# A change to a kernel

A Trainium2 kernel in raw Bass. Each change is traced through the code before it is run; then its result is given, and at the end why.

## The inputs

From the reference program:

~~~python
kernel_name = 'mk_xattn_ffn_d2_seqx_r8_260b86'
~~~

The reference program's inputs, by name, type and shape:

~~~text
x: float32 [4, 256, 256]
ctx_1024: float32 [4, 256, 128]
L0_xattn_in_proj_w: float32 [256, 128]
L0_xattn_conv_w: float32 [256, 4]
L0_xattn_conv_b: float32 [256]
L0_xattn_x_proj_w: float32 [40, 256]
L0_xattn_dt_proj_w: float32 [256, 8]
L0_xattn_dt_proj_b: float32 [256]
L0_xattn_A_log: float32 [256, 16]
L0_xattn_D: float32 [256]
L0_ffn_Wr: float32 [256, 8]
L0_ffn_Wg: float32 [8, 256, 176]
L0_ffn_Wu: float32 [8, 256, 176]
L0_ffn_Wd: float32 [8, 176, 256]
L0_ffn_Sg: float32 [256, 704]
L0_ffn_Su: float32 [256, 704]
L0_ffn_Sd: float32 [704, 256]
L0_ffn_Wsg: float32 [256, 1]
L1_xattn_Wq: float32 [256, 2048]
L1_xattn_Wk: float32 [128, 2048]
L1_xattn_Wv: float32 [128, 2048]
L1_xattn_Wo: float32 [2048, 256]
L1_xattn_gq: float32 [128]
L1_xattn_gk: float32 [128]
L1_ffn_Wg: float32 [16, 256]
L1_ffn_W1: float32 [16, 176, 256]
L1_ffn_W3: float32 [16, 176, 256]
L1_ffn_W2: float32 [16, 256, 176]
L1_ffn_Ws1: float32 [352, 256]
L1_ffn_Ws3: float32 [352, 256]
L1_ffn_Ws2: float32 [256, 352]
~~~

## The kernel

This version passes the check below. Parts that the changes do not touch are left out, as marked.

~~~python
from contextlib import ExitStack
import concourse.bass as bass
from concourse import mybir
P = 128
F32 = mybir.dt.float32
F32R = mybir.dt.float32r
BF16 = mybir.dt.bfloat16
ALU = mybir.AluOpType
ACT = mybir.ActivationFunctionType
AX_X = mybir.AxisListType.X
B, L, DM = 4, 256, 256
T = B * L
NT = T // P
KD = DM // P
HALF = T // 2
TPH = HALF // P
CD = 128
EPS = 1e-5
DI, DS, DC, DR = 256, 16, 4, 8
G = DI // P
LP = L + DC - 1
NBC = 2 * DS
FE = 176
H, HD = 16, 128
HP = 2
NPAIR = H // HP
PC_CONV, PC_CB, PC_DTB, PC_D, PC_A = 0, DC, DC + 1, DC + 2, DC + 3
PC_XP = PC_A + DS
PC_N = PC_XP + 3 * NBC + DR
# ... lines 30 to 45 left out
def keep_warm(pe, sh, n, count):
    for _ in range(count):
        pe.matmul(sh.bank(n), sh.zeros[:, 0:P], sh.zeros[:, :], start=True, stop=True, skip_group_check=True)
def product3(pe, out, a, b, first, last):
    pe.matmul(out, a[0], b[0], start=first, stop=False, skip_group_check=True)
    pe.matmul(out, a[0], b[1], start=False, stop=False, skip_group_check=True)
    return pe.matmul(out, a[1], b[0], start=False, stop=last, skip_group_check=True)
def mixer_block(nc, sh, d, after):
    with ExitStack() as ctx:
        def sb(name, shape, dt=F32):
            return ctx.enter_context(nc.sbuf_tensor("m_" + name, shape, dt))
        def sem(name):
# ... lines 58 to 67 stand in the diff
        mv = sb("mv", [P, NT, 2])
        vare = sb("vare", [P, NT])
        rstd = sb("rstd", [P, NT])
        nmr = sb("nmr", [P, NT])
        rows = sb("rows", [NBC, 2, HALF])
        bc_hi = sb("bc_hi", [3 * NBC, 2, HALF], BF16)
        bc_r = sb("bc_r", [3 * NBC, 2, HALF])
        bc3 = sb("bc3", [3 * NBC, 2, HALF], BF16)
        dt_lo = sb("dt_lo", [DR + 1, 2, HALF])
        an = sb("an", [P, G, DS])
        ae = sb("ae", [P, G, DS])
        dgd = sb("dgd", [P, G, P])
# ... lines 80 to 85 stand in the diff
        b_all = sb("b_all", [P, DS, HALF])
        dbu = sb("dbu", [P, DBU_RING, G, HALF])
        hst = sb("hst", [P, HST_RING, G * HALF])
# ... lines 89 to 96 stand in the diff
        pads, xin, conv_step, u_ready, bc_psum, pre, pre_kept = (
            sem(n) for n in ("pads", "xin", "conv_step", "u_ready", "bc_psum", "pre", "pre_kept"))
        dt_ready, rows_ready, bc_hi_s, bc_step = (
            sem(n) for n in ("dt_ready", "rows_ready", "bc_hi_done", "bc_step"))
        ln_step, ln_rstd, z_ready = (sem(n) for n in ("ln_step", "ln_rstd", "z_ready"))
        sp_abs, sp_exp, sp_ln, delta_step = (sem(n) for n in ("sp_abs", "sp_exp", "sp_ln", "delta_step"))
        a_exp, a_ready, dg_ready = (sem(n) for n in ("a_exp", "a_ready", "dg_ready"))
# ... lines 104 to 110 stand in the diff
        STEPS = 2 * DS
        def da_banks(k):
            return sh.banks(4 + 2 * (k % 2), 2)
        def pre_banks(h):
            return sh.banks(6 if h == 0 else 0, 2)
        def xz_bank(h):
            return bank(4 + h)
        C_BANK, Y = bank(0), sh.banks(2, 2)
        def turned_bank(b):
            return bank(4 + b)
# ... lines 121 to 130 stand in the diff
                    sp.dma_start(d["b_rows"][h], rows[0:DS, h, :]).then_inc(rows_out[h], 16)
                    sp.wait_ge(rows_out[h], 16)
                    for q in range(BQ):
                        part = slice(q * DS // BQ, (q + 1) * DS // BQ)
                        if h == 1:
                            sp.wait_ge(dbu_ready, (q + 1) * DS // BQ)
                        sp.dma_start(b_all[:, part, :],
                                     d["b_rows"][h:h + 1, part, :].to_broadcast([P, DS // BQ, HALF])).then_inc(b_in[q], 16)
            @block.tensor
# ... lines 140 to 153 stand in the diff
                def steps_in(h):
                    pe.wait_ge(dt_ready, h + 1)
                    for g in range(G):
                        mm = pe.matmul(pre_banks(h)[:, g * HALF:(g + 1) * HALF], w_dt[:, g * P:(g + 1) * P],
                                       dt_lo[:, h, :], start=True, stop=True)
                    mm.then_inc(pre, 1)
                def skip(h):
                    for g in range(G):
                        mm = pe.matmul(Y[:, g * HALF:(g + 1) * HALF], dgd[:, g, :], u[:, h, g, :],
                                       start=True, stop=False, skip_group_check=True)
                    return mm
                def c_rows(k):
                    pe.matmul(C_BANK, sel[:, k % DS, :], bc3[:, k // DS, :], start=True, stop=True).then_inc(c_psum, 1)
                def added(k):
                    pe.wait_ge(hc_ready, k + 1)
                    for g in range(G):
                        mm = pe.matmul(Y[:, g * HALF:(g + 1) * HALF], ident[:, :], hc[:, k % 2, g, :],
                                       start=False, stop=False, skip_group_check=True)
                    mm.then_inc(y_added, 1)
                def turned(b):
                    h = b // 2
                    for lc in range(2):
                        for g in range(G):
# ... lines 177 to 192 stand in the diff
                for k in range(STEPS):
                    if k + 1 == DS:
                        pe.wait_ge(bc_step, BC_ALL(1))
                    pe.wait_ge(hc_ready, k + 1)
                    if k + 1 < STEPS:
                        c_rows(k + 1)
                    if k == DS:
                        pe.wait_ge(y_kept, 1)
                        skip(1)
                    added(k)
                for b in range(B):
                    pe.wait_ge(yz_ready, b // 2 + 1)
                    turned(b)
            @block.scalar
            def _(act):
                act.dma_start(chan[:, :, :], d["chan"]).then_inc(chan_in, 16)
# ... lines 209 to 219 stand in the diff
                def b_and_c(h):
                    act.activation(rows[:, h, :], xz_bank(h)[0:NBC, :], ACT.Copy).then_inc(rows_ready, 1)
                    act.activation(bc_hi[:, h, :], xz_bank(h)[0:3 * NBC, :], ACT.Copy).then_inc(bc_hi_s, 1)
                    act.wait_ge(bc_hi_s, 2 * h + 1)
                    act.activation(bc3[0:NBC, h, :], bc_hi[0:NBC, h, :], ACT.Copy).then_inc(bc_hi_s, 1)
                def decays(k):
                    h, n = k // DS, k % DS
                    if k >= 2:
                        act.wait_ge(scanned, k - 1)
                    for g in range(G):
                        ins = act.activation(
                            da_banks(k)[:, g * HALF:(g + 1) * HALF].rearrange("p (b l) -> p b l", b=2)[:, :, 1:L],
                            delta[:, h, g, :].rearrange("p (b l) -> p b l", b=2)[:, :, 1:L], ACT.Exp,
                            scale=an[:, g, n:n + 1])
                    ins.then_inc(da_ready, 1)
                act.wait_ge(ctx_in[0], 32)
# ... lines 236 to 246 stand in the diff
                act.wait_ge(sp_abs, 1)
                act.activation(sp_e[:, 0, :], sp_e[:, 0, :], ACT.Exp, scale=-1.0).then_inc(sp_exp, 1)
                act.activation(ae[:, :, :], chan[:, :, PC_A:PC_A + DS], ACT.Exp).then_inc(a_exp, 1)
                low_rank(1)
                act.wait_ge(delta_step, SP_W(0))
                act.activation(delta[:, 0, :, :], sp_w[:, 0, :].rearrange("p (g t) -> p g t", g=G), ACT.Ln).then_inc(sp_ln, 1)
                b_and_c(1)
                act.wait_ge(pre, 2)
                act.activation(sp_x[:, :], pre_banks(1), ACT.Copy).then_inc(pre_kept, 1)
                act.wait_ge(a_ready, 1)
                act.wait_ge(pads, DA_ZERO)
                act.wait_ge(delta_step, DELTA(0))
                for k in range(STEPS):
# ... lines 260 to 272 stand in the diff
                        act.wait_ge(y_added, DS)
                        act.activation(y_first[:, :, :], Y.rearrange("p (g t) -> p g t", g=G), ACT.Copy).then_inc(y_kept, 1)
                act.preload_act_table_set("silu_and_others")
                act.wait_ge(ln_step, LN_SHIFT)
                for h in range(2):
                    for t in range(TPH * h, TPH * h + TPH):
                        ins = act.activation(zs[:, t, :], x[:, t, :], ACT.Silu, bias=nmr[:, t:t + 1], scale=rstd[:, t:t + 1])
                    ins.then_inc(z_ready, 1)
            @block.gpsimd
# ... lines 282 to 289 stand in the diff
                        pool.wait_ge(delta_step, DU(h))
                    if n % (DS // BQ) == 0:
                        pool.wait_ge(b_in[n * BQ // DS], 16 * h + 16)
                    if k >= DBU_RING:
# ... lines 294 to 328 stand in the diff
                    dve.wait_ge(sp_exp, h + 1)
                    dve.tensor_scalar(sp_w[:, h, :], sp_e[:, h, :], 1.0, None, ALU.add).then_inc(delta_step, 1)
                def t_part(h):
                    dve.wait_ge(delta_step, SP_W(h))
                    dve.scalar_tensor_tensor(sp_e[:, h, :], sp_w[:, h, :], -1.0, sp_e[:, h, :],
                                             ALU.add, ALU.subtract).then_inc(delta_step, 1)
                def r_part(h):
                    dve.wait_ge(delta_step, SP_T(h))
                    dve.scalar_tensor_tensor(sp_r[:, h, :], pre_banks(0) if h == 0 else sp_x[:, :], 0.0, sp_e[:, h, :],
                                             ALU.max, ALU.subtract).then_inc(delta_step, 1)
                def delta_part(h):
                    dve.wait_ge(delta_step, SP_R(h))
                    dve.wait_ge(sp_ln, h + 1)
                    v = delta[:, h, :, :].rearrange("p g t -> p (g t)")
# ... lines 343 to 349 stand in the diff
                    dve.wait_ge(dbu_ready, k + 1)
                    if k >= HST_RING:
                        dve.wait_ge(hc_ready, k - HST_RING + 1)
                    dve.tensor_tensor_scan(hst[:, k % HST_RING, :], da_banks(k), dbu[:, k % DBU_RING, :, :].rearrange("p g t -> p (g t)"),
                                           0.0, ALU.mult, ALU.add).then_inc(scanned, 1)
                def weighted(k):
                    dve.wait_ge(scanned, k + 1)
                    dve.wait_ge(c_psum, k + 1)
                    if k >= 2:
                        dve.wait_ge(y_added, k - 1)
                    dve.tensor_tensor(hc[:, k % 2, :, :], hst[:, k % HST_RING, :].rearrange("p (g t) -> p g t", g=G),
                                      C_BANK.unsqueeze(1).to_broadcast([P, G, HALF]), ALU.mult).then_inc(hc_ready, 1)
                def gated_out(h):
# ... lines 363 to 366 left out
                    dve.wait_ge(z_ready, h + 1)
                    for g in range(G):
                        y = y_first[:, g, :] if h == 0 else Y[:, g * HALF:(g + 1) * HALF]
                        z = zs[:, TPH * h:TPH * h + TPH, :].rearrange("p (b g) l -> p b g l", g=G)[:, :, g, :]
                        ins = dve.tensor_tensor(yz[:, g, h * HALF:(h + 1) * HALF].rearrange("p (b l) -> p b l", b=2),
                                                y.rearrange("p (b l) -> p b l", b=2), z, ALU.mult)
                    ins.then_inc(yz_ready, 1)
                def residual(b):
                    dve.wait_ge(yT, b + 1)
# ... lines 376 to 397 stand in the diff
                dve.wait_ge(a_exp, 1)
# ... lines 399 to 418 stand in the diff
                    residual(b)
                    if b == 1:
                        dve.wait_ge(x_new, 2)
                        norm_statistics(dve, sh, after, 0)
class NormSems:
    def __init__(self, sem, routed):
        self.step, self.var, self.rstd, self.normed, self.turned, self.hi, self.lo = (
            sem(n) for n in ("step", "var", "rstd", "normed", "turned", "hi", "lo"))
        if routed:
            self.full = sem("full")
def norm_statistics(dve, sh, s, h):
    tiles = range(h * TPH, (h + 1) * TPH)
    for t in tiles:
        dve.bn_stats(sh.st[:, t, :], sh.x[:, t, :]).then_inc(s.step, 1)
    for n, t in enumerate(tiles):
        dve.wait_ge(s.step, 2 * TPH * h + n + 1)
        dve.bn_aggr(sh.mv[:, t, :], sh.st[:, t, :]).then_inc(s.step, 1)
    dve.wait_ge(s.step, 2 * TPH * (h + 1))
    dve.tensor_scalar(sh.vare[:, h * TPH:(h + 1) * TPH], sh.mv[:, h * TPH:(h + 1) * TPH, 1], EPS, None,
                      ALU.add).then_inc(s.var, 1)
def norm_deviation(pool, sh, s, h):
    pool.wait_ge(s.var, h + 1)
    pool.tensor_tensor(sh.rstd[:, h * TPH:(h + 1) * TPH], sh.vare[:, h * TPH:(h + 1) * TPH],
                       sh.mhalf[:, 0:TPH], ALU.pow).then_inc(s.rstd, 1)
def norm_vector(dve, sh, s):
    norm_statistics(dve, sh, s, 1)
    for h in range(2):
        dve.wait_ge(s.rstd, h + 1)
        for t in range(h * TPH, (h + 1) * TPH):
            dve.tensor_scalar(sh.xn[:, t, :], sh.x[:, t, :], sh.mv[:, t, 0:1], sh.rstd[:, t:t + 1],
                              ALU.subtract, ALU.mult).then_inc(s.normed, 1)
def norm_tensor(pe, sh, s):
    keep_warm(pe, sh, 0, 12)
    for h in range(2):
        for k in range(KD):
            for t in range(h * TPH, (h + 1) * TPH):
                pe.wait_ge(s.normed, t + 1)
                mm = pe.transpose(sh.bank(4 + KD * h + k)[:, (t % TPH) * P:(t % TPH + 1) * P],
                                  sh.xn[:, t, k * P:(k + 1) * P], sh.ident[:, :])
            mm.then_inc(s.turned, 1)
def norm_scalar(act, sh, s, full=None):
    for h in range(2):
        tok = slice(h * HALF, (h + 1) * HALF)
        for k in range(KD):
            act.wait_ge(s.turned, KD * h + k + 1)
            act.activation(sh.xT_hi[:, k, tok], sh.bank(4 + KD * h + k), ACT.Copy).then_inc(s.hi, 1)
            if full is not None:
                act.activation(full[:, k, tok], sh.bank(4 + KD * h + k), ACT.Copy).then_inc(s.full, 1)
def norm_lo_vector(dve, sh, s, full=None):
    for h in range(2):
        tok = slice(h * HALF, (h + 1) * HALF)
        for k in range(KD):
            dve.wait_ge(s.hi if full is None else s.full, KD * h + k + 1)
            whole = sh.bank(4 + KD * h + k) if full is None else full[:, k, tok]
            dve.tensor_tensor(sh.xT_lo[:, k, tok], whole, sh.xT_hi[:, k, tok], ALU.subtract).then_inc(s.lo, 1)
# ... lines 474 to 476 left out
def moe_block(nc, sh, tag, s, after, weights, router, scratch, experts, shared, groups, gated, out):
# ... lines 478 to 483 left out
    with ExitStack() as ctx:
        def sb(name, shape, dt=F32):
            return ctx.enter_context(nc.sbuf_tensor(f"{tag}_{name}", shape, dt))
        def sem(name):
            return ctx.enter_context(nc.semaphore(f"{tag}_{name}"))
        bank, ident, x = sh.bank, sh.ident, sh.x
# ... lines 490 to 519 left out
        wr_in, logits, route, ex_ready, cw_ready, cT_psum, cT_ready, cT_out = (
            sem(n) for n in ("wr_in", "logits", "route", "ex_ready", "cw_ready", "cT_psum", "cT_ready", "cT_out"))
        raw_in = [sem(f"raw_in{i}") for i in range(2)]
        comb_in = [sem(f"comb_in{i}") for i in range(2)]
        gu_hi_s, gu_lo_s, dn_hi_s, dn_lo_s = (sem(n) for n in ("gu_hi_done", "gu_lo_done", "dn_hi_done", "dn_lo_done"))
        gate_ps, up_ps, silu_s, su_s, hid_s, h_hi_s, h_lo_s, down_s = (
            sem(n) for n in ("gate_ps", "up_ps", "silu_done", "su_done", "hid_done", "h_hi_done", "h_lo_done", "down_done"))
        shared_ready = sem("shared_ready")
        if gated:
            gw_ready, gate_logit = sem("gw_ready"), sem("gate_logit")
        x_back = sem("x_back")
        if out is not None:
            stored = sem("stored")
# ... lines 533 to 536 left out
        with nc.Block() as block:
            def broadcast(sp, c):
                sp.wait_ge(hid_s, 2 * (c - 2) + 2)
                for a, b, e in segments(c - SC):
                    sp.dma_start(comb[a:b, c % 2, :], scratch[e:e + 1, :].to_broadcast([b - a, T])).then_inc(comb_in[c % 2], 16)
            @block.sync
            def _(sp):
                sp.dma_start(wr[:, :, :], router).then_inc(wr_in, 16)
                for c in range(NC):
                    if c >= 2:
                        sp.wait_ge(dn_lo_s, c - 1)
                    sp.dma_start(raw[:, c % 2, :], weights[c]).then_inc(raw_in[c % 2], 16)
                    if c == 3:
                        sp.wait_ge(cT_ready, 1)
# ... lines 551 to 553 left out
                        sp.wait_ge(cT_out, 16 * NT)
                    if c >= SC:
                        broadcast(sp, c)
                if out is not None:
                    for q in range(NT // 2):
                        sp.wait_ge(x_back, q + 1)
                        sp.dma_start(out.rearrange("(t p) f -> p t f", p=P)[:, 2 * q:2 * q + 2, :],
                                     x[:, 2 * q:2 * q + 2, :]).then_inc(stored, 16)
                    sp.wait_ge(stored, 16 * (NT // 2))
            @block.tensor
            def _(pe):
                norm_tensor(pe, sh, s)
                def gate_up(j, slot, half):
                    tok = slice(half * HALF, (half + 1) * HALF)
                    for what, (dst, done) in enumerate(((gate_bank(half), gate_ps), (up_bank(half), up_ps))):
                        for k in range(KD):
                            w = slice((what * KD + k) * P, (what * KD + k + 1) * P)
                            mm = product3(pe, dst, (gu_hi[:, slot, w], gu_lo[:, slot, w]),
                                          (sh.xT_hi[:, k, tok], sh.xT_lo[:, k, tok]), k == 0, k == KD - 1)
                        mm.then_inc(done, 1)
                def down(slot, hslot, half, first=False):
                    for n in range(TPH):
                        t = half * TPH + n
                        tok = slice(n * P, (n + 1) * P)
                        mm = product3(pe, bank(t // 2)[:, (t % 2) * DM:(t % 2 + 1) * DM],
                                      (h_hi[:, hslot, tok], h_lo[:, hslot, tok]),
                                      (dn_hi[:, slot, :], dn_lo[:, slot, :]), first and t % 2 == 0, False)
                    mm.then_inc(down_s, 1)
# ... lines 582 to 586 left out
                if gated:
                    pe.wait_ge(gw_ready, 2)
                    for h in range(2):
                        tok = slice(h * HALF, (h + 1) * HALF)
                        for k in range(KD):
                            mm = product3(pe, bank(2 + h), (gw_hi[:, k, :], gw_lo[:, k, :]),
                                          (sh.xT_hi[:, k, tok], sh.xT_lo[:, k, tok]), k == 0, k == KD - 1)
                    mm.then_inc(gate_logit, 1)
                gate_up(1, 0, 1)
                pe.wait_ge(wr_in, 16)
                for t in range(NT):
                    pe.wait_ge(s.full, KD * (t // TPH + 1))
                    for k in range(KD):
                        mm = pe.matmul(bank(0)[:, t * experts:(t + 1) * experts], xT[:, k, t * P:(t + 1) * P],
                                       wr[:, k, 0:experts], start=(k == 0), stop=(k == KD - 1))
                mm.then_inc(logits, 1)
                def step(i, q):
# ... lines 604 to 610 left out
                    if first and q == 3:
                        pe.wait_ge(cw_ready, 1)
                        pe.transpose(gate_bank(1)[0:NT * experts, 0:P], cw[:, :, :].rearrange("p t e -> p (t e)"),
                                     ident[:, :]).then_inc(cT_psum, 1)
# ... lines 615 to 632 left out
            def _(act):
                act.wait_ge(raw_in[0], 16)
                act.activation(gu_hi[:, 0, :], raw[:, 0, 0:GU], ACT.Copy).then_inc(gu_hi_s, 1)
# ... lines 636 to 641 left out
                def chunk(c, par, pair, first=False, last=False):
                    for half in range(2):
# ... lines 644 to 650 left out
                        act.activation(sg[:, hs, :], gate_bank(half), ACT.Silu).then_inc(silu_s, 1)
# ... lines 652 to 810 left out
def attention_block(nc, sh, d, s, after):
    with ExitStack() as ctx:
        def sb(name, shape, dt=F32):
            return ctx.enter_context(nc.sbuf_tensor("a_" + name, shape, dt))
        def sem(name):
            return ctx.enter_context(nc.semaphore("a_" + name))
        bank, ident, x = sh.bank, sh.ident, sh.x
# ... lines 818 to 861 left out
        Q, K, V, QT, KT, OUT = (bank(n) for n in (2, 3, 4, 5, 6, 7))
        OT = V
# ... lines 864 to 866 left out
        with nc.Block() as block:
# ... lines 868 to 878 left out
            def _(pe):
                norm_tensor(pe, sh, s)
                def project(n, parts, banks=(Q, K, V)):
                    slot, b = (n // B) % 2, n % B
                    for which in parts:
                        dst = banks[which]
                        base, ks = ((0, KD), (KD, 1), (KD + 1, 1))[which]
                        for tile in range(2):
                            tok = slice(b * L + tile * P, b * L + (tile + 1) * P)
                            for k in range(ks):
                                a = (sh.xT_hi[:, k, tok], sh.xT_lo[:, k, tok]) if which == 0 else (sh.c_hi[:, tok], sh.c_lo[:, tok])
                                w = slice((base + k) * HP * HD, (base + k + 1) * HP * HD)
                                mm = product3(pe, dst[:, tile * HP * HD:(tile + 1) * HP * HD], a,
                                              (w_hi[:, slot, w], w_lo[:, slot, w]), k == 0, k == ks - 1)
                    return mm
                def heads_turned(n):
                    for which, dst in enumerate((QT, KT)):
                        for hh in range(HP):
                            for tile in range(2):
                                mm = pe.transpose(dst[:, hh * L + tile * P:hh * L + (tile + 1) * P],
# ... lines 899 to 901 left out
                def scores(t, n):
                    for hh in range(HP):
                        if not (isinstance(t, int) and t == 0):
                            pe.wait_ge(pT_lo_s, HP * t + (hh + 1 - HP))
                        for tile in range(2):
                            mm = pe.matmul(bank(hh)[:, tile * L:(tile + 1) * L],
# ... lines 908 to 910 left out
                def probabilities_turned(t, n):
                    for hh in range(HP):
                        pe.wait_ge(pn_s, HP * t + hh + 1)
                        for kt in range(2):
                            for tile in range(2):
                                mm = pe.transpose(bank(hh)[:, kt * L + tile * P:kt * L + (tile + 1) * P],
                                                  pn[:, n % 2, 2 * hh + tile, kt * P:(kt + 1) * P], ident[:, :])
                        mm.then_inc(pT_ps, 1)
                def values(n):
                    for hh in range(HP):
                        for kt in range(2):
                            f = slice((kt * HP + hh) * HD, (kt * HP + hh + 1) * HD)
                            tok = slice(kt * L, (kt + 1) * L)
                            mm = product3(pe, OT[:, hh * L:(hh + 1) * L], (v_hi[:, n % 4, f], v_lo[:, n % 4, f]),
                                          (pT_hi[:, n % 2, hh, tok], pT_lo[:, n % 2, hh, tok]), kt == 0, kt == 1)
                    mm.then_inc(o_ps, 1)
                def output(n):
                    slot = (n // B) % 2
                    for tile in range(2):
                        for hh in range(HP):
                            tok = slice(hh * L + tile * P, hh * L + (tile + 1) * P)
                            w = slice(hh * DM, (hh + 1) * DM)
                            mm = product3(pe, OUT[:, tile * DM:(tile + 1) * DM], (oT_hi[:, n % 2, tok], oT_lo[:, n % 2, tok]),
# ... lines 934 to 988 left out
            def _(act):
# ... lines 990 to 1011 left out
                def keys_turned(t, n):
                    act.activation(kT[:, n % 2, :], KT, ACT.Copy, scale=gg[:, :]).then_inc(kT_s, 1)
                def softmax(t, n, hh):
# ... lines 1015 to 1017 left out
                    for tile in range(2):
                        m = 2 * hh + tile
                        ins = act.activation(pe_[:, n % 2, m, :], bank(hh)[:, tile * L:(tile + 1) * L], ACT.Exp,
                                             bias=nmax[:, n % 2, m:m + 1], accum_out=rsum[:, n % 2, m:m + 1])
                    ins.then_inc(exp_s, 1)
                def probabilities(t, n):
                    if not (isinstance(t, int) and t < 2):
                        act.wait_ge(o_ps, t - 1)
                    for hh in range(HP):
                        act.wait_ge(pT_ps, HP * t + hh + 1)
                        act.activation(pT_hi[:, n % 2, hh, :], bank(hh), ACT.Copy).then_inc(pT_hi_s, 1)
                def values_out(t, n):
# ... lines 1030 to 1032 left out
                    act.activation(oT_hi[:, n % 2, :], OT, ACT.Copy).then_inc(oT_hi_s, 1)
# ... lines 1034 to 1040 left out
                def step(i, n):
# ... lines 1042 to 1062 left out
                    if n % B == 0:
# ... lines 1064 to 1067 left out
                        act.activation(w_hi[:, slot, :], raw[:, slot, 0:QKV], ACT.Copy).then_inc(w_hi_s, 1)
                    if n % B == 1:
                        if not (static and t < B):
                            act.wait_ge(out_ps, t - 1)
                        act.activation(o_hi[:, slot, :], raw[:, slot, QKV:WPAIR], ACT.Copy).then_inc(wo_hi_s, 1)
                steps(act, step)
            @block.gpsimd
            def _(pool):
                norm_deviation(pool, sh, s, 1)
                pool.wait_ge(w_hi_s, 1)
                pool.tensor_tensor(w_lo[:, 0, :], raw[:, 0, 0:QKV], w_hi[:, 0, :], ALU.subtract).then_inc(w_lo_s, 1)
                def weights_lo(count, slot):
                    pool.wait_ge(w_hi_s, count)
                    pool.tensor_tensor(w_lo[:, slot, :], raw[:, slot, 0:QKV], w_hi[:, slot, :], ALU.subtract).then_inc(w_lo_s, 1)
# ... lines 1082 to 1085 left out
                def values_lo(t, n):
                    pool.wait_ge(v_s, t + 1)
                    pool.tensor_tensor(v_lo[:, n % 4, :], v[:, n % 2, :], v_hi[:, n % 4, :], ALU.subtract).then_inc(v_lo_s, 1)
                def rms(t, n):
# ... lines 1090 to 1092 left out
                    pool.tensor_tensor(rr[:, n % 2, :], ss[:, n % 2, :], sh.eps[:, :], ALU.add).then_inc(mse_s, 1)
                    pool.wait_ge(mse_s, t + 1)
                    pool.tensor_tensor(rr[:, n % 2, :], rr[:, n % 2, :], sh.mhalf[:, 0:8], ALU.pow).then_inc(rr_s, 1)
# ... lines 1096 to 1113 left out
            def _(dve):
# ... lines 1115 to 1117 left out
                dve.scalar_tensor_tensor(gg[:, :], gq[:, :], HD ** -0.5, gk[:, :], ALU.mult, ALU.mult).then_inc(gg_ready, 1)
                def mean_squares(t, n):
# ... lines 1120 to 1122 left out
                    dve.tensor_reduce(ss[:, n % 2, :], sq[:, n % 2, :].rearrange("p (a f) -> p a f", f=HD), AX_X,
                                      ALU.add).then_inc(ms, 1)
                def normed(t, n):
# ... lines 1126 to 1128 left out
                    dve.tensor_tensor(qkn[:, n % 2, :].rearrange("p (a f) -> p a f", f=HD),
                                      qk_banks(t).rearrange("p (a f) -> p a f", f=HD),
                                      rr[:, n % 2, :].unsqueeze(2).to_broadcast([P, 8, HD]), ALU.mult).then_inc(qkn_s, 1)
# ... lines 1132 to 1147 left out
                def values_out(t, n):
                    dve.wait_ge(oT_hi_s, t + 1)
                    dve.tensor_tensor(oT_lo[:, n % 2, :], OT, oT_hi[:, n % 2, :], ALU.subtract).then_inc(oT_s, 1)
                def residual(t, n):
# ... lines 1152 to 1154 left out
                    dve.tensor_tensor(xs, xs, OUT, ALU.add).then_inc(out_s, 1)
# ... lines 1156 to 1189 left out
def build(nc, d, out, stages=4):
    with ExitStack() as ctx:
        sh = Shared()
        def sb(name, shape, dt=F32):
            return ctx.enter_context(nc.sbuf_tensor(name, shape, dt))
        psum = ctx.enter_context(nc.psum_tensor("psum", [P, 8, 512], F32))
        sh.bank = lambda n: psum[:, n, :]
        sh.banks = lambda n, k: psum[:, n:n + k, :].rearrange("p b n -> p (b n)")
        sh.x = sb("x", [P, NT, DM])
        sh.xn = sb("xn", [P, NT, DM])
        sh.ident = sb("ident", [P, P])
        sh.ctxT = sb("ctxT", [P, T])
        sh.c_hi = sb("c_hi", [P, T], F32R)
        sh.c_lo = sb("c_lo", [P, T], F32R)
        sh.mhalf = sb("mhalf", [P, 8])
        sh.eps = sb("eps", [P, 8])
        sh.zeros = sb("zeros", [P, HALF], BF16)
        sh.st = sb("st", [P, NT, 6])
        sh.mv = sb("mv", [P, NT, 2])
        sh.vare = sb("vare", [P, NT])
        sh.rstd = sb("rstd", [P, NT])
# ... lines 1211 to 1213 left out
        sh.xT_hi = sb("xT_hi", [P, KD, T], F32R)
        sh.xT_lo = sb("xT_lo", [P, KD, T], F32R)
# ... lines 1216 to 1221 left out
        if stages in (1, 3):
            stored = ctx.enter_context(nc.semaphore("stored"))
            with nc.Block() as block:
                @block.sync
                def _(sp):
                    sp.dma_start(out.rearrange("(t p) f -> p t f", p=P), sh.x[:, :, :]).then_inc(stored, 16)
                    sp.wait_ge(stored, 16)
def layout(a):
# ... lines 1230 to 1232 left out
    def channels(v):
        return v.reshape(G, P, -1).transpose(1, 0, 2)
    def moe(gate, up, down, n):
        gate, up = (w.reshape(KD, P, n, P).transpose(2, 1, 0, 3) for w in (gate, up))
        down = down.reshape(n, P, DM)
        return c(np.concatenate([gate.reshape(n, P, -1), up.reshape(n, P, -1), down], axis=2))
    def wide(w, shared):
        return np.concatenate([np.pad(shared, ((0, 0), (0, -shared.shape[1] % P))),
                               w.transpose(1, 0, 2).reshape(DM, -1)], axis=1)
    def tall(w, shared):
        return np.concatenate([np.pad(shared, ((0, -shared.shape[0] % P), (0, 0))), w.reshape(-1, DM)], axis=0)
    m = "L0_xattn_"
    f = "L0_ffn_"
    q = "L1_xattn_"
    e = "L1_ffn_"
    out = {
# ... lines 1249 to 1254 stand in the diff
            a[m + "A_log"]] + [a[m + "x_proj_w"][DR:].T] * 3 + [a[m + "x_proj_w"][:DR].T], axis=1))),
        "ident": np.eye(P, dtype=np.float32),
        "moe0": moe(wide(a[f + "Wg"], a[f + "Sg"]), wide(a[f + "Wu"], a[f + "Su"]),
                    tall(a[f + "Wd"], a[f + "Sd"]), chunks_of(8, 704)),
        "route0": c(np.concatenate([a[f + "Wr"], a[f + "Wsg"]], axis=1).reshape(KD, P, -1).transpose(1, 0, 2)),
        "moe1": moe(wide(a[e + "W1"].transpose(0, 2, 1), a[e + "Ws1"].T), wide(a[e + "W3"].transpose(0, 2, 1), a[e + "Ws3"].T),
                    tall(a[e + "W2"].transpose(0, 2, 1), a[e + "Ws2"].T), chunks_of(16, 352)),
        "route1": c(a[e + "Wg"].T.reshape(KD, P, -1).transpose(1, 0, 2)),
        "gq": a[q + "gq"].reshape(HD, 1),
        "gk": a[q + "gk"].reshape(HD, 1),
    }
    pair = [a[q + "Wq"].reshape(KD, P, NPAIR, HP * HD).transpose(2, 1, 0, 3).reshape(NPAIR, P, -1),
            a[q + "Wk"].reshape(P, NPAIR, HP * HD).transpose(1, 0, 2),
            a[q + "Wv"].reshape(P, NPAIR, HP * HD).transpose(1, 0, 2),
            a[q + "Wo"].reshape(NPAIR, HP, HD, DM).transpose(0, 2, 1, 3).reshape(NPAIR, HD, -1)]
    out["w_pair"] = c(np.concatenate(pair, axis=2))
    sel = np.zeros((3, NBC, DS, P), np.uint16)
    for r in range(DS):
        sel[:, DS + r, r, :] = 0x3F80
    out["sel"] = c(sel.reshape(3 * NBC, DS, P))
    return out
def program(nc, arrays, stages=4):
# ... lines 1277 to 1279 left out
    d["scratch0"] = nc.dram_tensor("scratch0", (8, T), F32).ap()
    d["scratch1"] = nc.dram_tensor("scratch1", (16, T), F32).ap()
    out = nc.dram_tensor("out", (T, DM), F32, kind="ExternalOutput").ap()
    build(nc, d, out, stages)
def kernel(**inputs):
# ... lines 1285 to 1290 left out
    return r.results[0]["out"].reshape(B, L, DM)
~~~

## The check

Each version is built for the chip and then run in the instruction-level simulator with its race detector on. The run must end, and the outputs must be finite and agree with the reference within bounds. A version can fail by a data race, a semaphore race, a deadlock, NaN or inf, wrong values, a read of memory that it has not written, or a refusal by the build. The simulator fills memory that was never written with NaN and refuses most reads of bytes that still belong to an earlier tile. The race detector takes semaphore waits and drains, with what follows from them, as order. Queue order serves between TensorE's matmuls and transposes, except in the row-tile case below; on another engine it does not order a compute instruction's write after an earlier compute instruction's read, whatever the distance. It also counts as data races, when nothing orders them, two engines on one PSUM bank and 32-partition quadrant, reads included; two matmuls from different row tiles of one tiling mode into one bank and quadrant; and two Pool instructions in which different Q7 cores both read or both write the same 16 partitions, the cores being counted from each operand's start partition. A wait on an engine's compute instruction covers its earlier compute instructions. Most reads of SBUF or PSUM bytes last written under another tensor's name are refused, padding included.

## Change 1, to the kernel above

~~~diff
--- before.py
+++ after.py
@@ -58,10 +58,13 @@
             return ctx.enter_context(nc.semaphore("m_" + name))
         x, ident, bank = sh.x, sh.ident, sh.bank
         w_in = sb("w_in", [P, DI])
+        taps_row = sb("taps_row", [1, G * DC * P])
+        ones = sb("ones", [1, P])
+        w_tap = sb("w_tap", [P, G, DC, P])
         chan = sb("chan", [P, G, PC_N])
         w_dt = sb("w_dt", [DR + 1, DI])
         sel = sb("sel", [3 * NBC, DS, P], BF16)
-        conv = sb("conv", [P, 2, G, HALF])
+        conv = sb("conv", [P, G, HALF])
         u = sb("u", [P, 2, G, HALF])
         zs = sb("zs", [P, NT, L])
         st = sb("st", [P, NT, 6])
@@ -80,6 +83,7 @@
         sp_x = sb("sp_x", [P, G * HALF])
         sp_e = sb("sp_e", [P, 2, G * HALF])
         sp_w = sb("sp_w", [P, 2, G * HALF])
+        sp_a = sb("sp_a", [P, G * HALF])
         sp_r = sb("sp_r", [P, 2, G * HALF])
         delta = sb("delta", [P, 2, G, HALF])
         du = sb("du", [P, 2, G, HALF])
@@ -89,8 +93,8 @@
         hc = sb("hc", [P, 2, G, HALF])
         y_first = sb("y_first", [P, G, HALF])
         yz = sb("yz", [P, G, T])
-        chan_in, dt_in, ident_in, x_in, sel_in = (
-            sem(n) for n in ("chan_in", "dt_in", "ident_in", "x_in", "sel_in"))
+        chan_in, dt_in, taps_in, x_in, sel_in = (
+            sem(n) for n in ("chan_in", "dt_in", "taps_in", "x_in", "sel_in"))
         ctx_in = [sem(f"ctx_in{h}") for h in range(2)]
         rows_out = [sem(f"rows_out{h}") for h in range(2)]
         b_in = [sem(f"b_in{q}") for q in range(BQ)]
@@ -104,7 +108,9 @@
         BC_R, BC_MID, BC_ALL = (lambda h, n=n: 3 * h + n for n in (1, 2, 3))
         SP_W, SP_T, SP_R, DELTA, DU = (lambda h, n=n: 5 * h + n for n in (1, 2, 3, 4, 5))
         LN_VAR, LN_SHIFT = 2 * NT + 1, 2 * NT + 2
-        PADS, DA_ZERO = 4, 6
+        PADS, DA_ZERO = 5, 7
+        XIN_BROADCAST, XIN_CONV, XIN_LATE = (1, 2), (3, 6), (4, 5)
+        U = ((1, 3), (2, 4))
         da_ready, dbu_ready, scanned, c_psum, hc_ready, y_added = (
             sem(n) for n in ("da_ready", "dbu_ready", "scanned", "c_psum", "hc_ready", "y_added"))
         y_kept, yz_ready, yT, x_new, c_hi_s = (sem(n) for n in ("y_kept", "yz_ready", "yT", "x_new", "c_hi_done"))
@@ -121,10 +127,11 @@
         with nc.Block() as block:
             @block.sync
             def _(sp):
+                sp.dma_start(taps_row[:, :], d["taps"]).then_inc(taps_in, 16)
                 sp.dma_start(w_in[:, :], d["w_in"]).then_inc(ctx_in[0], 16)
                 sp.dma_start(sh.ctxT[:, 0:HALF], d["ctxT"][:, 0:HALF]).then_inc(ctx_in[0], 16)
                 sp.dma_start(sh.ctxT[:, HALF:T], d["ctxT"][:, HALF:T]).then_inc(ctx_in[1], 16)
-                sp.dma_start(ident[:, :], d["ident"]).then_inc(ident_in, 16)
+                sp.dma_start(ident[:, :], d["ident"]).then_inc(sel_in, 16)
                 sp.dma_start(x[:, :, :], d["x"].rearrange("(t p) f -> p t f", p=P)).then_inc(x_in, 16)
                 for h in range(2):
                     sp.wait_ge(rows_ready, h + 1)
@@ -140,14 +147,22 @@
             def _(pe):
                 pe.wait_ge(pads, 1)
                 keep_warm(pe, sh, 7, 4)
-                for h in range(2):
-                    pe.wait_ge(ctx_in[h], 32 if h == 0 else 16)
-                    for g in range(G):
-                        pe.matmul(bank(2 * h + g), w_in[:, g * P:(g + 1) * P],
-                                  sh.ctxT[:, h * HALF:(h + 1) * HALF], start=True, stop=True).then_inc(xin, 1)
+                pe.wait_ge(pads, PADS)
+                pe.wait_ge(taps_in, 16)
+                for g in range(G):
+                    pe.matmul(bank(6 + g), ones[:, :], taps_row[:, g * DC * P:(g + 1) * DC * P], start=True, stop=True)\
+                        .then_inc(xin, 1)
+                def convolved(g):
+                    pe.wait_ge(conv_step, g + 1)
+                    src = sh.ctxT[:, 0:HALF].rearrange("p (b l) -> p b l", b=2)
+                    dst = bank(g).rearrange("p (b l) -> p b l", b=2)
+                    for late in range(DC):
+                        mm = pe.matmul(dst[:, :, late:L], w_tap[:, g, DC - 1 - late, :], src[:, :, 0:L - late],
+                                       start=(late == 0), stop=(late == DC - 1), skip_group_check=True)
+                    mm.then_inc(xin, 1)
                 def project(h):
                     for g in range(G):
-                        pe.wait_ge(u_ready, G * h + g + 1)
+                        pe.wait_ge(u_ready, U[h][g])
                         mm = pe.matmul(xz_bank(h)[0:3 * NBC + DR, :], chan[:, g, PC_XP:PC_N], u[:, h, g, :],
                                        start=(g == 0), stop=(g == G - 1))
                     mm.then_inc(bc_psum, 1)
@@ -177,16 +192,23 @@
                             mm = pe.transpose(turned_bank(b)[:, lc * DM + g * P:lc * DM + (g + 1) * P],
                                               yz[:, g, b * L + lc * P:b * L + (lc + 1) * P], ident[:, :])
                     mm.then_inc(yT, 1)
+                pe.wait_ge(ctx_in[0], 32)
+                convolved(0)
+                pe.wait_ge(ctx_in[1], 16)
+                for g in range(G):
+                    pe.matmul(bank(2 + g), w_in[:, g * P:(g + 1) * P], sh.ctxT[:, HALF:T], start=True, stop=True)\
+                        .then_inc(xin, 1)
+                convolved(1)
                 pe.wait_ge(chan_in, 16)
                 project(0)
                 pe.wait_ge(dt_in, 16)
                 steps_in(0)
                 project(1)
-                pe.wait_ge(conv_step, DC * 2 * G)
                 steps_in(1)
                 pe.wait_ge(dg_ready, 1)
+                pe.wait_ge(conv_step, G + DC * G)
                 skip(0)
-                pe.wait_ge(sel_in, 16)
+                pe.wait_ge(sel_in, 32)
                 pe.wait_ge(bc_step, BC_ALL(0))
                 pe.wait_ge(pre_kept, 1)
                 c_rows(0)
@@ -209,11 +231,14 @@
                 act.dma_start(w_dt[:, :], d["w_dt"]).then_inc(dt_in, 16)
                 act.dma_start(sel[:, :, :], d["sel"].bitcast(BF16)).then_inc(sel_in, 16)
                 act.preload_act_table_set("silu_and_others")
-                def gated(h):
-                    for g in range(G):
-                        act.wait_ge(conv_step, DC * (G * h + g + 1))
-                        act.activation(u[:, h, g, :], conv[:, h, g, :], ACT.Silu, bias=chan[:, g, PC_CB:PC_CB + 1])\
-                            .then_inc(u_ready, 1)
+                def gated(h, g):
+                    if h == 0:
+                        act.wait_ge(xin, XIN_CONV[g])
+                        v = bank(g)
+                    else:
+                        act.wait_ge(conv_step, G + DC * (g + 1))
+                        v = conv[:, g, :]
+                    act.activation(u[:, h, g, :], v, ACT.Silu, bias=chan[:, g, PC_CB:PC_CB + 1]).then_inc(u_ready, 1)
                 def low_rank(h):
                     act.wait_ge(bc_psum, h + 1)
                     act.activation(dt_lo[0:DR, h, :], xz_bank(h)[3 * NBC:3 * NBC + DR, :], ACT.Copy).then_inc(dt_ready, 1)
@@ -236,11 +261,13 @@
                 act.wait_ge(ctx_in[1], 16)
                 act.activation(sh.c_hi[:, :], sh.ctxT[:, :], ACT.Copy).then_inc(c_hi_s, 1)
                 act.wait_ge(chan_in, 16)
-                gated(0)
+                gated(0, 0)
+                gated(1, 0)
+                gated(0, 1)
                 act.wait_ge(pads, PADS)
                 low_rank(0)
+                gated(1, 1)
                 b_and_c(0)
-                gated(1)
                 act.preload_act_table_set("natural_log_exp_and_others")
                 act.wait_ge(pre, 1)
                 act.activation(sp_e[:, 0, :], pre_banks(0), ACT.Abs).then_inc(sp_abs, 1)
@@ -260,13 +287,23 @@
                     if k == DS:
                         act.wait_ge(delta_step, DELTA(1))
                     decays(k)
+                    if k == 1:
+                        act.wait_ge(bc_step, BC_R(1))
+                        act.activation(bc3[NBC:2 * NBC, 1, :], bc_r[NBC:2 * NBC, 1, :], ACT.Copy)
+                        act.activation(bc3[2 * NBC:3 * NBC, 1, :], bc_r[2 * NBC:3 * NBC, 1, :], ACT.Copy).then_inc(bc_step, 1)
                     if k == 3:
                         act.wait_ge(pre_kept, 1)
                         act.activation(sp_e[:, 1, :], sp_x[:, :], ACT.Abs).then_inc(sp_abs, 1)
                         act.wait_ge(sp_abs, 2)
                         act.activation(sp_e[:, 1, :], sp_e[:, 1, :], ACT.Exp, scale=-1.0).then_inc(sp_exp, 1)
+                    if k == 4:
+                        act.wait_ge(sp_exp, 2)
+                        act.activation(sp_w[:, 1, :], sp_e[:, 1, :], ACT.Identity, bias=1.0).then_inc(delta_step, 1)
+                        act.wait_ge(delta_step, SP_W(1))
+                        act.activation(sp_a[:, :], sp_w[:, 1, :], ACT.Identity, scale=-1.0, bias=1.0).then_inc(sp_exp, 1)
+                    if k == 5:
+                        act.activation(sp_x[:, :], sp_x[:, :], ACT.Relu).then_inc(sp_abs, 1)
                     if k == 6:
-                        act.wait_ge(delta_step, SP_W(1))
                         act.activation(delta[:, 1, :, :], sp_w[:, 1, :].rearrange("p (g t) -> p g t", g=G), ACT.Ln)\
                             .then_inc(sp_ln, 1)
                     if k == DS + 2:
@@ -282,8 +319,27 @@
             def _(pool):
                 pool.wait_ge(c_hi_s, 1)
                 pool.tensor_tensor(sh.c_lo[:, :], sh.ctxT[:, :], sh.c_hi[:, :], ALU.subtract)
-                pool.wait_ge(ln_step, LN_VAR)
-                pool.tensor_tensor(rstd[:, :], vare[:, :], sh.mhalf[:, 0:NT], ALU.pow).then_inc(ln_rstd, 1)
+                def c_low(h):
+                    pool.wait_ge(bc_step, BC_MID(h))
+                    pool.tensor_tensor(bc3[2 * NBC:3 * NBC, h, :], bc_r[2 * NBC:3 * NBC, h, :], bc3[2 * NBC:3 * NBC, h, :],
+                                       ALU.subtract).then_inc(bc_step, 1)
+                def t_part(h):
+                    pool.wait_ge(sp_exp, 3)
+                    pool.tensor_tensor(sp_e[:, h, :], sp_e[:, h, :], sp_a[:, :], ALU.add).then_inc(delta_step, 1)
+                def r_part(h):
+                    pool.wait_ge(delta_step, SP_T(h))
+                    pool.wait_ge(sp_abs, 3)
+                    pool.tensor_tensor(sp_r[:, h, :], sp_x[:, :], sp_e[:, h, :], ALU.add).then_inc(delta_step, 1)
+                def delta_part(h):
+                    pool.wait_ge(delta_step, SP_R(h))
+                    pool.wait_ge(sp_ln, h + 1)
+                    v = delta[:, h, :, :].rearrange("p g t -> p (g t)")
+                    pool.tensor_tensor(v, v, sp_r[:, h, :], ALU.add).then_inc(delta_step, 1)
+                def du_part(h):
+                    pool.wait_ge(delta_step, DELTA(h))
+                    pool.wait_ge(u_ready, U[h][1])
+                    pool.tensor_tensor(du[:, h, :, :], delta[:, h, :, :], u[:, h, :, :], ALU.mult).then_inc(delta_step, 1)
+                beside = {4: c_low, 6: t_part, 8: r_part, 10: delta_part, 12: du_part}
                 for k in range(STEPS):
                     h, n = k // DS, k % DS
                     if n == 0:
@@ -294,35 +350,46 @@
                         pool.wait_ge(scanned, k - DBU_RING + 1)
                     pool.tensor_tensor(dbu[:, k % DBU_RING, :, :], du[:, h, :, :],
                                        b_all[:, n:n + 1, :].to_broadcast([P, G, HALF]), ALU.mult).then_inc(dbu_ready, 1)
+                    if k == 2:
+                        pool.wait_ge(ln_step, LN_VAR)
+                        pool.tensor_tensor(rstd[:, :], vare[:, :], sh.mhalf[:, 0:NT], ALU.pow).then_inc(ln_rstd, 1)
+                    if k in beside:
+                        beside[k](1)
                 norm_deviation(pool, sh, after, 0)
             @block.vector
             def _(dve):
                 dve.memset(sh.zeros[:, :], 0.0).then_inc(pads, 1)
                 dve.memset(sh.mhalf[:, :], -0.5).then_inc(pads, 1)
                 dve.memset(sh.eps[:, :], EPS).then_inc(pads, 1)
+                dve.memset(ones[:, :], 1.0).then_inc(pads, 1)
                 dve.memset(dt_lo[:, :, :], 1.0).then_inc(pads, 1)
-                def taps(h):
+                def weighed_taps(g):
+                    dve.wait_ge(xin, XIN_BROADCAST[g])
+                    dve.tensor_tensor(w_tap[:, g, :, :], bank(6 + g).rearrange("p (j c) -> p j c", j=DC),
+                                      w_in[:, g * P:(g + 1) * P].unsqueeze(1).to_broadcast([P, DC, P]), ALU.mult)\
+                        .then_inc(conv_step, 1)
+                def taps():
                     for g in range(G):
-                        dve.wait_ge(xin, G * h + g + 1)
-                        src = bank(2 * h + g).rearrange("p (b l) -> p b l", b=2)
-                        out = conv[:, h, g, :].rearrange("p (b l) -> p b l", b=2)
+                        dve.wait_ge(xin, XIN_LATE[g])
+                        src = bank(2 + g).rearrange("p (b l) -> p b l", b=2)
+                        out = conv[:, g, :].rearrange("p (b l) -> p b l", b=2)
                         for n, j in enumerate(reversed(range(DC))):
                             w = chan[:, g, PC_CONV + j:PC_CONV + j + 1]
                             late = DC - 1 - j
                             if late == 0:
                                 dve.tensor_scalar(out, src, w, None, ALU.mult).then_inc(conv_step, 1)
                             else:
-                                dve.wait_ge(conv_step, DC * (G * h + g) + n)
+                                dve.wait_ge(conv_step, G + DC * g + n)
                                 dve.scalar_tensor_tensor(out[:, :, late:L], src[:, :, 0:L - late], w, out[:, :, late:L],
                                                          ALU.mult, ALU.add).then_inc(conv_step, 1)
-                def c_parts(h):
+                def c_rest(h):
                     dve.wait_ge(bc_hi_s, 2 * h + 1)
                     dve.tensor_tensor(bc_r[:, h, :], xz_bank(h)[0:3 * NBC, :], bc_hi[:, h, :], ALU.subtract).then_inc(bc_step, 1)
+                def c_parts(h):
                     dve.wait_ge(bc_step, BC_R(h))
                     dve.tensor_copy(bc3[NBC:2 * NBC, h, :], bc_r[NBC:2 * NBC, h, :])
                     dve.tensor_copy(bc3[2 * NBC:3 * NBC, h, :], bc_r[2 * NBC:3 * NBC, h, :]).then_inc(bc_step, 1)
                     dve.wait_ge(bc_step, BC_MID(h))
-                    dve.wait_ge(bc_hi_s, 2 * h + 2)
                     dve.tensor_tensor(bc3[2 * NBC:3 * NBC, h, :], bc_r[2 * NBC:3 * NBC, h, :], bc3[2 * NBC:3 * NBC, h, :],
                                       ALU.subtract).then_inc(bc_step, 1)
                 def w_part(h):
@@ -343,7 +410,7 @@
                     dve.tensor_tensor(v, v, sp_r[:, h, :], ALU.add).then_inc(delta_step, 1)
                 def du_part(h):
                     dve.wait_ge(delta_step, DELTA(h))
-                    dve.wait_ge(u_ready, G * (h + 1))
+                    dve.wait_ge(u_ready, U[h][1])
                     dve.tensor_tensor(du[:, h, :, :], delta[:, h, :, :], u[:, h, :, :], ALU.mult).then_inc(delta_step, 1)
                 def scan(k):
                     dve.wait_ge(da_ready, k + 1)
@@ -376,22 +443,20 @@
                     xs = x[:, 2 * b:2 * b + 2, :].rearrange("p t f -> p (t f)")
                     dve.tensor_tensor(xs, xs, turned_bank(b), ALU.add).then_inc(x_new, 1)
                 dve.wait_ge(pads, PADS)
+                dve.wait_ge(ctx_in[0], 32)
+                for g in range(G):
+                    weighed_taps(g)
                 dve.wait_ge(chan_in, 16)
-                taps(0)
-                taps(1)
-                dve.wait_ge(ident_in, 16)
+                taps()
+                dve.wait_ge(sel_in, 32)
                 for g in range(G):
                     ins = dve.tensor_scalar(dgd[:, g, :], ident[:, :], chan[:, g, PC_D:PC_D + 1], None, ALU.mult)
                 ins.then_inc(dg_ready, 1)
+                c_rest(0)
                 c_parts(0)
                 dve.wait_ge(x_in, 16)
-                for t in range(NT):
+                for t in range(TPH):
                     dve.bn_stats(st[:, t, :], x[:, t, :]).then_inc(ln_step, 1)
-                for t in range(NT):
-                    dve.wait_ge(ln_step, t + 1)
-                    dve.bn_aggr(mv[:, t, :], st[:, t, :]).then_inc(ln_step, 1)
-                dve.wait_ge(ln_step, 2 * NT)
-                dve.tensor_scalar(vare[:, :], mv[:, :, 1], EPS, None, ALU.add).then_inc(ln_step, 1)
                 w_part(0)
                 t_part(0)
                 r_part(0)
@@ -399,20 +464,26 @@
                 dve.tensor_scalar(an[:, :, :], ae[:, :, :], -1.0, None, ALU.mult).then_inc(a_ready, 1)
                 delta_part(0)
                 du_part(0)
-                c_parts(1)
+                c_rest(1)
+                dve.wait_ge(bc_step, BC_R(1))
                 for k in range(2):
                     v = da_banks(k).rearrange("p (s l) -> p s l", l=L)
                     dve.memset(v[:, :, 0:1], 0.0).then_inc(pads, 1)
-                dve.wait_ge(ln_rstd, 1)
-                dve.scalar_tensor_tensor(nmr[:, :], mv[:, :, 0], -1.0, rstd[:, :], ALU.mult, ALU.mult).then_inc(ln_step, 1)
-                beside = {5: w_part, 6: t_part, 7: r_part, 9: delta_part, 10: du_part}
+                for t in range(TPH, NT):
+                    dve.bn_stats(st[:, t, :], x[:, t, :]).then_inc(ln_step, 1)
+                for t in range(NT):
+                    dve.wait_ge(ln_step, t + 1)
+                    dve.bn_aggr(mv[:, t, :], st[:, t, :]).then_inc(ln_step, 1)
+                dve.wait_ge(ln_step, 2 * NT)
+                dve.tensor_scalar(vare[:, :], mv[:, :, 1], EPS, None, ALU.add).then_inc(ln_step, 1)
                 scan(0)
                 for k in range(STEPS):
                     if k + 1 < STEPS:
                         scan(k + 1)
                     weighted(k)
-                    if k in beside:
-                        beside[k](1)
+                    if k == 8:
+                        dve.wait_ge(ln_rstd, 1)
+                        dve.scalar_tensor_tensor(nmr[:, :], mv[:, :, 0], -1.0, rstd[:, :], ALU.mult, ALU.mult).then_inc(ln_step, 1)
                 for h in range(2):
                     gated_out(h)
                 for b in range(B):
@@ -1249,6 +1320,7 @@
         "ctxT": c(a["ctx_1024"].reshape(T, CD).T),
         "x": c(a["x"].reshape(T, DM)),
         "w_in": c(a[m + "in_proj_w"].T),
+        "taps": c(a[m + "conv_w"].reshape(G, P, DC).transpose(0, 2, 1).reshape(1, -1)),
         "w_dt": c(np.concatenate([a[m + "dt_proj_w"].T, a[m + "dt_proj_b"][None, :]], axis=0)),
         "chan": c(channels(np.concatenate([
             a[m + "conv_w"], a[m + "conv_b"][:, None], a[m + "dt_proj_b"][:, None], a[m + "D"][:, None],
~~~

### Trace

1. The hunks, in order.
- SBUF: `taps_row` [1,1024], `ones` [1,128], `w_tap` [128,2,4,128] and `sp_a` are new; `conv` loses its h axis.
- `ident_in` becomes `taps_in`; `ident` now counts on `sel_in` (32).
- `PADS, DA_ZERO = 5, 7`; tables `XIN_*` and `U`.
- PE: taps broadcast into banks 6, 7; the h=0 convolution by matmul into banks 0, 1; the h=1 projection into banks 2, 3; the `conv_step` wait moves from before `steps_in(1)` to before `skip(0)`.
- ACT: `gated(h, g)` reordered; h=1 pieces added at k=1, 4, 5.
- Pool: `c_low`, `t_part`, `r_part`, `delta_part`, `du_part` for h=1; `rstd` at k=2.
- DVE: `weighed_taps`, `taps()` for h=1, `c_rest` split off, `dve.wait_ge(bc_hi_s, 2 * h + 2)` removed, statistics moved.
- Layout: `taps`.

2. Counts. `pads`: five memsets, then two, giving 5 and 7. `xin` in PE order: broadcasts 1, 2; `convolved(0)` 3; banks 2, 3 give 4, 5; `convolved(1)` 6. The tables match. `conv_step`, all DVE: 1, 2 from `weighed_taps`, 3 to 6 for g=0, 7 to 10 for g=1; `G + DC * (g + 1)` is 6, 10 and `G + DC * G` is 10. `u_ready` order (0,0), (1,0), (0,1), (1,1) gives `U = ((1, 3), (2, 4))`.

3. New PE operands. The broadcast writes 128 partitions by 512 fp32 columns, one bank. `ones` is covered by `pads` 5, `taps_row` by `taps_in` 16. `w_in` reaches DVE by `dve.wait_ge(ctx_in[0], 32)`. In `convolved`, late=0 has `start=True` over all 512 columns; late=1..3 add tap `DC - 1 - late` onto columns late..255 of each batch, the pairing of the old DVE loop. `w_tap[p,g,j,c] = conv_w[gP+c,j] * w_in[p,gP+c]` is linear, so values agree. The K=1 matmuls use banks 6, 7 from partition 0; `keep_warm` on bank 7 is full-array and ahead in queue order.

4. PSUM handovers at the start. Banks 6, 7: DVE reads, then `steps_in(0)` writes; `convolved(1)` waited `conv_step` 2. Banks 0, 1: ACT's Silu reads give `u_ready` 1 and 3; `steps_in(1)` overwrites them after `project(0)` waited 3. Banks 2, 3: `skip(0)` waits `conv_step` 10. Bank 4: ACT reads in `low_rank(0)` and `b_and_c(0)`; DVE's `c_rest(0)` waits `bc_hi_s` 1, which covers ACT's earlier reads. Each handover has its wait.

5. Deadlock at the start? `project(0)` needs `u_ready` 3, which needs `conv_step` 6 (needs `xin` 4) and `xin` 6 (needs `conv_step` 2). DVE's `taps()` needs only `xin` 4, 5, issued before `convolved(1)`. No cycle.

6. `bc_step` with three engines. Values 1 to 4 come from DVE in order. ACT waits 4 and gives 5; Pool's `c_low` waits 5 and gives 6; PE waits 6 at k=15. `dve.wait_ge(bc_step, BC_R(1))` comes before 5 can exist, and 5 requires 4, so value 4 is always DVE's. The same wait orders the read of bank 5 before the memsets of banks 4, 5. `c_low` starts all three operands at partition 64, so cores 4, 5 touch their own partitions; the earlier dbu product shares no buffer with it.

7. `delta_step` for h=1. ACT gives 6 at k=4, after waiting `DELTA(0)` = 4 only. Can 6 overtake DVE's increment 5 (`du_part(0)`), so that Pool's wait `DU(0)` is met wrongly? `decays(4)` waits `scanned` 3, and the scans follow `du_part(0)` on DVE, so 5 is complete first. Pool gives 7, 8, 9, 10, each behind a wait on the one before; 7 waits `sp_exp` 3, which follows `SP_W(1)`. The chain is single.

8. h=1 softplus values. Old: t = (w−1)−e, r = max(x,0)−t. New: `sp_a` = 1−w, `sp_e` = e+1−w = −t, r = relu(x)+`sp_e`. Equal. Pool's write of `sp_e[:, 1]` follows ACT's read through `sp_exp` 3. The Relu overwrites `sp_x` after the Abs read, ordered by `act.wait_ge(sp_abs, 2)`. The Ln at k=6 lost its wait, but k=4 already waited `SP_W(1)`. Abs, Exp, Identity: the Trainium skill, "ScalarE: Activation LUTs", puts relu, copy, identity and abs in every set. `du_part` waits `u_ready` 4.

9. Cycles in the main loop? Pool after dbu 6 needs ACT k=4 (`scanned` 3, needing dbu 2); after dbu 8, ACT k=5; after dbu 10, ACT k=6. After dbu 2 Pool needs `LN_VAR` 17, which DVE gives before `scan(0)` without Pool. DVE at k=8 waits `ln_rstd`, given at Pool k=2. ACT k=16 needs `DELTA(1)` 9 from Pool k=10. ACT k=1 needs `c_rest(1)`, which needs `b_and_c(1)`, earlier on ACT. All resolve. `ln_step`: 8 stats, 8 aggregates, 17, 18, all DVE; the aggregate's wait t+1 ≤ 8 counts stats.

10. The removed wait `bc_hi_s, 2 * h + 2`. It ordered ACT's `act.activation(bc3[0:NBC, h, :], ...)` before `BC_ALL(h)`, hence before `c_rows`, whose matmul reads `bc3[:, k // DS, :]`, all 96 partitions. What orders that write now?
For h=0: `c_rows(0)` has `pe.wait_ge(pre_kept, 1)`; `pre_kept` is incremented by an ACT instruction after `b_and_c(0)` and also after `b_and_c(1)`. A wait on an engine's compute instruction covers its earlier compute instructions, so both halves are ordered. For h=1, ACT's increment 5 covers it again.

11. `bc_r` read by ACT at k=1 is behind `BC_R(1)`; Pool reads it through 5. `bc_hi[:, 1]` read by DVE behind `bc_hi_s` 3.

12. Moved memsets of banks 4 to 7. Banks 6, 7 were last read by `r_part(0)` on DVE, covered by `delta_part`'s wait `SP_R(0)`; ACT's Abs read reaches DVE via `sp_exp` 1. Bank 4's read by `c_rest(0)` is covered by `BC_R(0)`. `decays(0)` waits `pads` 7. The first `scan` follows the memsets through `da_ready`.

13. `steps_in(1)` lost `conv_step` 16, which guarded DVE's reads of banks 0, 1; DVE no longer reads them there. `C_BANK` = bank 0 is rewritten after `pre_kept`. `ident` for `turned` is covered by `sel_in` 32, the full sum of two DMAs. `conv[:, g]`: the late=0 write has no earlier reader; later taps wait `G + DC*g + n` (3, 4, 5; 7, 8, 9).

14. Pool neighbours. `rstd` at k=2 and the dbu products use start partition 0 throughout. `du[:, 1]` is read at k=16 behind `DU(1)`. `c_lo` carries no increment in either version; later Pool increments cover it. The lines that declare `d["taps"]` (1277 to 1279) and `BQ`, `DBU_RING` are left out. SBUF grows by 4 + 0.5 + 4 + 4 − 4 = 8.5 KiB per partition; the mixer's printed tensors with the shared ones come to roughly 175 KiB before the rings, whose depths are unseen, so the total cannot be formed.

15. Weighing. Counts, handovers, values and wait chains all close. The riskiest new access is `c_rows(0)` reading `bc3[0:NBC, 0, :]` without the removed `bc_hi_s` wait, closed by `pe.wait_ge(pre_kept, 1)`; next is ACT's increment of `delta_step`, closed by `act.wait_ge(scanned, k - 1)`. SBUF space remains the open risk. The forecast is a pass.

Verdict before the run: it passes the check (chance of passing: 66 in 100).

### Result

The version failed with a data race.

~~~text
RaceCondition: Serialization hazard (Pool instruction with Q7 core 4 reading SBUF partitions 64-79 then Pool instruction with Q7 core 0 reading SBUF partitions 64-79): the earlier instruction is Pool instruction #12 and engine Pool is only synchronized with Pool instructions through #8 when the current instruction issues; two Q7 cores both reading, or both writing, the same 16 SBUF partitions at the same time can corrupt data and hang the Pool engine (seen on trn2 hardware). Make the Pool engine wait for the earlier instruction's completion before it issues the current one.
Earlier instruction:
I-487 :  PL TensorTensor wait:S[m_scanned]>=2 out=[dt.float32@m_dbu_set+1024:[[3072, 128], [1, 1024]]] in=[dt.float32@m_du_set:[[2048, 128], [1, 1024]], dt.float32@m_b_all_set+2048:[[8192, 128], [0, 2], [1, 512]]] op=AluOpType.mult  update:S[m_dbu_ready]++1
Current instruction:
I-489 :  PL TensorTensor wait:S[m_bc_step]>=5 out=[dt.bfloat16@m_bc3_set+66048:[[1024, 32], [1, 512]]] in=[dt.float32@m_bc_r_set+66048:[[1024, 32], [1, 512]], dt.bfloat16@m_bc3_set+66048:[[1024, 32], [1, 512]]] op=AluOpType.subtract  update:S[m_bc_step]++1
~~~

## Trying a fix

`c_low(1)` starts all its operands at partition 64 (2 * NBC). The Q7 cores are counted from there, so core 0 reads partitions 64-79. The earlier instruction, the dbu product of k=4 (`m_scanned` >= 2, ring slot 1), starts at partition 0, and its core 4 reads the same partitions. The current instruction waits only for `bc_step` 5, which ACT gives at k=1, so Pool is synchronized through #8, not #12. The `beside` entry `4: c_low` brought a partial-partition instruction onto Pool. The repair needs Pool to wait for `dbu_ready` 5, given by that product, before `c_low`. The same overlap follows it: the product of k=5 has core 4 on partitions 64-79 again, so Pool must also wait for `c_low`'s own increment, `BC_ALL(1)` = 6. Both waits fit in `c_low`; the other printed Pool instructions start at partition 0.

~~~diff
--- before.py
+++ after.py
@@ -321,7 +321,9 @@
                 pool.tensor_tensor(sh.c_lo[:, :], sh.ctxT[:, :], sh.c_hi[:, :], ALU.subtract)
                 def c_low(h):
+                    pool.wait_ge(dbu_ready, 5)
                     pool.wait_ge(bc_step, BC_MID(h))
                     pool.tensor_tensor(bc3[2 * NBC:3 * NBC, h, :], bc_r[2 * NBC:3 * NBC, h, :], bc3[2 * NBC:3 * NBC, h, :],
                                        ALU.subtract).then_inc(bc_step, 1)
+                    pool.wait_ge(bc_step, BC_ALL(h))
                 def t_part(h):
                     pool.wait_ge(sp_exp, 3)
~~~

`dbu_ready` reaches 5 with the product of k=4, already issued, and 6 on `bc_step` comes from `c_low` itself, so neither wait can close a cycle. They separate `c_low` from the products on both sides. No count or buffer changes, and later increments of either semaphore come after its wait. The remaining risk is a second fault in the later softplus pieces on ACT and Pool, whose traced chains look closed. Chance of passing: 86 in 100.

The patched version passed the check.

The patched version passed, so the two waits together remove the reported overlap and no hidden fault showed; it was not run on a chip. The patch cures the fault and leaves `c_low` on Pool. It gives up the overlap of `c_low` with the k=4 and k=5 products. The second wait follows from the same rule, but no run tested either wait alone. The try derives "synchronized through #8" from `bc_step` 5. That point comes instead from the wait for `scanned` 2 at the k=4 product, which covers the products up to k=1; `bc_step` 5 covers no later product. No other printed place needs mending.

## Why change 1 failed

The deciding rule is in the check's statement and the message: two Pool instructions in which different Q7 cores both read, or both write, the same 16 partitions race unless a wait or an explicit drain orders them, even in different tensors. Before the change this subtraction ran on DVE in `c_parts`, and the printed mixer Pool operands all started at partition 0, which gave each partition the same core every time. The message says that this can corrupt data and hang the Pool engine, as seen on trn2.

The trace in hindsight. Step 6 went wrong: "`c_low` starts all three operands at partition 64, so cores 4, 5 touch their own partitions; the earlier dbu product shares no buffer with it." It assumed a fixed mapping of core k to partitions 16k..16k+15, and it assumed that a race needs a shared buffer. The check's statement denies both: it counts cores "from each operand's start partition", and its rule concerns partitions, not tensors.

Step 14, "Pool neighbours", noted that the products "use start partition 0 throughout" but never set that against the start at 64. Step 15 therefore left `c_low` out of its risks. Step 12 speaks of "Moved memsets", but the diff leaves those memsets where they were; this had no part in the failure. The semaphore counts and the 8.5 KiB growth recount correctly, and the patched version passed with both unchanged. Step 14's rough 175 KiB is low: the printed shapes, without the rings and without `xT_hi` and `xT_lo`, come to about 183 KiB; this had no part in the failure.

To carry over. When an instruction moves onto Pool, compare its operands' start partition with those of the Pool instructions before and after it. Compare reads with reads and writes with writes. Where the starts put different cores on the same 16 partitions, as with 64 against 0 here, look for a wait on the earlier instruction's completion before the later one, on each side, whether or not the instructions share a tensor.
